# A change to a kernel

A Trainium2 kernel in Tile for eight cores. Each change is traced through the code before it is run; then its result is given, and at the end why.

## The inputs

From the reference program:

~~~python
kernel_name = 'mk_vit_tower_cls_d1_tok_img512_r4_693f46'
~~~

The reference program's inputs, by name, type and shape, before any split over the cores:

~~~text
x: bfloat16 [128, 64, 64, 128]
cls_tok: bfloat16 [1, 1, 128]
L0_tok_conv_w: bfloat16 [3, 3, 1, 128]
L0_tok_conv_b: bfloat16 [128]
L0_attn_W_proj: bfloat16 [128, 128, 4]
L0_attn_W_filt: bfloat16 [128, 128, 3]
L0_ffn_Wg: bfloat16 [128, 8]
L0_ffn_W1: bfloat16 [8, 128, 512]
L0_ffn_b1: bfloat16 [8, 512]
L0_ffn_W2: bfloat16 [8, 512, 128]
L0_ffn_b2: bfloat16 [8, 128]
L0_ffn_ln_g: bfloat16 [128]
L0_ffn_ln_b: bfloat16 [128]
L0_ffn_out_g: bfloat16 [128]
L0_ffn_out_b: bfloat16 [128]
~~~

## The kernel

This version passes the check below.

~~~python
import contextlib
import numpy as np
import concourse.bass as bass
from concourse import mybir
from concourse.libnrt import PhysicalAddress, logical_to_physical_core_id, get_dma_mask_from_physical
BF = mybir.dt.bfloat16
F32 = mybir.dt.float32
U32 = mybir.dt.uint32
ALU = mybir.AluOpType
ACTF = mybir.ActivationFunctionType
EPS = 1e-5
NPAIR = 8
BATCHES = [(0, 1), (2, 3), (4, 5), (6,), (7,)]
XPAIRS = 4
NCTX = 3
NFFN = 6
SHIFT = 0.25
def input_shard_spec():
    return {"x": (("core_a", "core_b", "hbm"), None, None, None)}
def _bf16(a):
    import ml_dtypes
    return np.ascontiguousarray(np.asarray(a, np.float64).astype(np.float32).astype(ml_dtypes.bfloat16))
def _constants():
    R = np.zeros((2, 64, 3, 2, 8))
    for i in range(2):
        for dy in range(3):
            for oy in range(8):
                lo, hi = 8 * oy - 1 + dy, 8 * oy + 6 + dy
                R[i, max(lo, 0):min(hi, 63) + 1, dy, i, oy] = 1.0 / 64
    R = R.reshape(128, 48)
    t = np.arange(64)[:, None]
    w = np.pi * (2 * np.arange(64)[None, :] + 1) / 128
    C, S = np.cos(t * w), np.sin(t * w)
    def blk(m):
        z = np.zeros((128, 128))
        z[:64, :64] = m
        z[64:, 64:] = m
        return z
    fwd = np.stack([blk(C - S), blk(C), blk(-S)], 1)
    inv = np.stack([blk((C - S).T), blk(-S.T), blk(-C.T)], 1) / 64
    half = 64
    tt = np.arange(65)[:, None]
    fr = 10000.0 ** (-np.arange(half) / half)
    phi = tt * fr[None, :]
    pe = np.concatenate([np.sin(phi), np.cos(phi)], 1)
    Gr, Gi = C.T @ pe[:64], -S.T @ pe[:64]
    dup = lambda g: np.concatenate([g, g], 0).T
    G = np.stack([dup(Gr), dup(Gi - Gr), dup(Gr + Gi),
                  np.concatenate([pe[1:], pe[1:]], 0).T,
                  np.repeat(pe[:1], 128, 0).T], 1)
    ident = np.eye(128)[:, None, :]
    cb = np.concatenate([R.reshape(128, 1, 48).reshape(128, 48), ident.reshape(128, 128),
                         fwd.reshape(128, 384), inv.reshape(128, 384)], 1)
    return _bf16(cb), np.ascontiguousarray(G.reshape(128, 640).astype(np.float32))
class Sched:
    CROSS, SAME = 0.2, 0.12
    def __init__(self):
        self.t = dict(PE=0.0, ACT=0.0, DVE=0.0, POOL=0.0, SP=0.0)
        self.written, self.read = {}, {}
        self.streams = []
        self.n = 0
    @staticmethod
    def names(aps):
        return [a if isinstance(a, str) else a.name for a in aps]
    def lag(self, ev, eng):
        t, e = ev
        if e != eng:
            return t + self.CROSS
        return t + (0.0 if e in ("PE", "SP") else self.SAME)
    def earliest(self, op):
        eng = op.eng
        s = self.t[eng]
        for n in op.ins:
            if n in self.written:
                s = max(s, self.lag(self.written[n], eng))
        for n in op.outs:
            if n in self.written:
                s = max(s, self.lag(self.written[n], eng))
            if n in self.read:
                s = max(s, self.lag(self.read[n], eng))
        return s
    def commit(self, op):
        s = self.earliest(op)
        e = s + op.dur
        print('PRED', op.eng, '%.3f %.3f' % (s, op.dur), op.outs[0] if op.outs else '-')
        self.t[op.eng] = e
        for n in op.ins:
            if e > self.read.get(n, (0, ""))[0]:
                self.read[n] = (e, op.eng)
        for n in op.outs:
            self.written[n] = (e, op.eng)
        op.fn()
    def add(self, gen, prio):
        self.streams.append([gen, prio, None, False])
    def step(self, s, value=None):
        try:
            s[2] = s[0].send(value)
        except StopIteration:
            s[2] = None
            self.streams.remove(s)
    def issue(self, s):
        for op in s[2]:
            self.commit(op)
        self.step(s)
    def run(self):
        for s in list(self.streams):
            self.step(s)
        while self.streams:
            moved = True
            while moved:
                moved = False
                for s in list(self.streams):
                    r = s[2]
                    if isinstance(r, Queue) and r.items:
                        self.step(s, r.items.pop(0))
                        moved = True
            best = None
            for s in self.streams:
                r = s[2]
                if isinstance(r, Queue):
                    continue
                if isinstance(r, Alloc):
                    if not r.pool.free:
                        continue
                    est = self.t[r.eng]
                    for n in r.ins:
                        if n in self.written:
                            est = max(est, self.lag(self.written[n], r.eng))
                    f = min(r.pool.free, key=self.free_at)
                    est = max(est, self.free_at(f) + self.CROSS)
                else:
                    est = self.earliest(r[0])
                key = (round(est, 3), s[1])
                if best is None or key < best[0]:
                    best = (key, s)
            assert best is not None, [(type(s[2]).__name__, s[1]) for s in self.streams]
            s = best[1]
            r = s[2]
            if isinstance(r, Alloc):
                f = min(r.pool.free, key=self.free_at)
                r.pool.free.remove(f)
                self.step(s, f)
                assert isinstance(s[2], list)
            self.issue(s)
    def free_at(self, tile):
        n = tile[:].name
        return max(self.read.get(n, (0, ""))[0], self.written.get(n, (0, ""))[0])
class Queue:
    def __init__(self, items=()):
        self.items = list(items)
    def put(self, v):
        self.items.append(v)
class Pool:
    def __init__(self, tiles):
        self.free = list(tiles)
    def put(self, t):
        self.free.append(t)
class Alloc:
    def __init__(self, pool, eng, *ins):
        self.pool, self.eng, self.ins = pool, eng, Sched.names(ins)
class Op:
    def __init__(self, eng, dur, outs, ins, fn):
        self.eng, self.dur, self.fn = eng, dur, fn
        self.outs, self.ins = Sched.names(outs), Sched.names(ins)
def kernel(tc, ins, outs):
    nc = tc.nc
    out = outs[0]
    x = ins["x"]
    cb_np, G_np = _constants()
    cb_d = nc.inline_tensor(cb_np, name="const_bf")
    G_d = nc.inline_tensor(G_np, name="const_g")
    PE, ACT, DVE, POOL, SP = nc.tensor, nc.scalar, nc.vector, nc.gpsimd, nc.sync
    sched = Sched()
    def size(ap):
        n = 1
        for d in ap.shape[1:]:
            n *= d
        return n
    def mm(o, lhsT, rhs, start=True, stop=True, f32=False):
        return Op("PE", max(25, size(rhs) / 1.9 * (4 if f32 else 1)) / 1000, [o], [lhsT, rhs],
                  lambda: PE.matmul(o, lhsT=lhsT, rhs=rhs, start=start, stop=stop))
    def transpose(o, i, ident):
        return Op("PE", 0.07, [o], [i], lambda: PE.transpose(o, i, ident))
    def copy(o, i):
        return [Op("ACT", (51 + 0.833 * size(o)) / 1000, [o], [i], lambda: ACT.copy(out=o, in_=i))]
    def act(o, i, func, **kw):
        return [Op("ACT", (51 + 0.833 * size(o)) / 1000, [o], [i], lambda: ACT.activation(out=o, in_=i, func=func, **kw))]
    def aps(*a):
        return [v for v in a if v is not None and not isinstance(v, (int, float))]
    def dve(name, o, dur=None, reads=(), **kw):
        n = size(o)
        ptr = any(k.startswith("scalar") and v is not None and not isinstance(v, (int, float)) for k, v in kw.items())
        rd = [v for k, v in kw.items() if k in ("in0", "in1", "in_", "in_max", "in_values", "scalar", "scalar1", "scalar2")]
        return [Op("DVE", (65 + 60 * ptr + 1.04 * n) / 1000 if dur is None else dur, [o], aps(*rd), lambda: getattr(DVE, name)(out=o, **kw))]
    def pool(name, o, dur, **kw):
        rd = [v for k, v in kw.items() if k in ("in0", "in1", "in_", "scalar1", "scalar2")]
        return [Op("POOL", dur, [o], aps(*rd), lambda: getattr(POOL, name)(out=o, **kw))]
    with contextlib.ExitStack() as es:
        cpool = es.enter_context(tc.tile_pool(name="const", bufs=1))
        ppool = es.enter_context(tc.tile_pool(name="psum", bufs=1, space=bass.MemoryType.PSUM))
        counter = [0]
        def T(shape, dtype, name):
            return cpool.tile(shape, dtype, name=name)
        def make(n, shape, dtype, name, where=cpool):
            return Pool([where.tile(shape, dtype, name=f"{name}{i}") for i in range(n)])
        ps_s = make(2, [128, 512], F32, "pss", ppool)
        ps_m = make(2, [128, 512], F32, "psm", ppool)
        ps_h = make(2, [128, 512], F32, "psh", ppool)
        ps_o = make(2, [128, 512], F32, "pso", ppool)
        xt = [T([128, 16, 128], BF, f"x{i}") for i in range(4 * XPAIRS)]
        dma = [1.1]
        def moved(tile, nbytes):
            n = tile[:].name
            dma[0] = max(dma[0], sched.read.get(n, (0, ""))[0] + 1.5) + nbytes / 330e3
            sched.written[n] = (dma[0] + 1.6, "SP")
        def load_quarter(p, q):
            t = xt[4 * (p % XPAIRS) + q]
            SP.dma_start(out=t[:], in_=x[2 * p:2 * p + 2, :, 16 * q:16 * q + 16, :].rearrange("i y x c -> (i y) x c"))
            moved(t, 128 * 4096)
        cb = T([128, 944], BF, "cb")
        ACT.dma_start(out=cb[:], in_=cb_d[:, :])
        moved(cb, 128 * 1888)
        for q in range(4):
            load_quarter(0, q)
        Rm = cb[:, 0:48]
        ident = cb[:, 48:176]
        fwd = [cb[:, 176 + 128 * k:176 + 128 * (k + 1)] for k in range(3)]
        inv = [cb[:, 560 + 128 * k:560 + 128 * (k + 1)] for k in range(3)]
        rows = T([11, 128], BF, "rows")
        ACT.dma_start(out=rows[0:9, :], in_=ins["L0_tok_conv_w"].rearrange("a b o c -> (a b o) c"))
        ACT.dma_start(out=rows[9:10, :], in_=ins["L0_ffn_ln_g"].rearrange("(o c) -> o c", o=1))
        ACT.dma_start(out=rows[10:11, :], in_=ins["L0_ffn_ln_b"].rearrange("(o c) -> o c", o=1))
        convb = T([1, 128], BF, "convb")
        ACT.dma_start(out=convb[:], in_=ins["L0_tok_conv_b"].rearrange("(o c) -> o c", o=1))
        ACT.preload_act_table(ACTF.Gelu_apprx_tanh)
        mhalf = T([128, 4], F32, "mhalf")
        POOL.memset(mhalf[:], -0.5)
        S_pool = make(NCTX, [128, 15, 16, 8], BF, "S")
        for st in S_pool.free:
            POOL.memset(st[:, 9:15], 0.0)
        b1r = T([1, 8, 512], BF, "b1r")
        POOL.dma_start(out=b1r[:], in_=ins["L0_ffn_b1"].rearrange("(o e) h -> o e h", o=1))
        Wg = T([128, 8], BF, "Wg")
        POOL.dma_start(out=Wg[:], in_=ins["L0_ffn_Wg"][:, :])
        b2 = T([8, 128], BF, "b2")
        POOL.dma_start(out=b2[:], in_=ins["L0_ffn_b2"][:, :])
        og = T([128, 128], BF, "og")
        POOL.dma_start(out=og[:], in_=ins["L0_ffn_out_g"][:].partition_broadcast(128))
        ob = T([128, 128], BF, "ob")
        POOL.dma_start(out=ob[:], in_=ins["L0_ffn_out_b"][:].partition_broadcast(128))
        iota = T([128, 8], F32, "iota")
        POOL.iota(iota[:], pattern=[[1, 8]], base=0, channel_multiplier=0, allow_small_or_imprecise_dtypes=True)
        sched.t["POOL"] = 7.0
        sched.t["ACT"] = 4.0
        Wf = T([128, 384], BF, "Wf")
        SP.dma_start(out=Wf[:], in_=ins["L0_attn_W_filt"].rearrange("w v s -> w (v s)"))
        moved(Wf, 2 ** 17)
        Wp = T([128, 512], BF, "Wp")
        SP.dma_start(out=Wp[:], in_=ins["L0_attn_W_proj"].rearrange("w v s -> w (v s)"))
        moved(Wp, 2 ** 17)
        clsb = T([128, 128], BF, "clsb")
        SP.dma_start(out=clsb[:], in_=ins["cls_tok"][0, 0, :].partition_broadcast(128))
        moved(clsb, 2 ** 16)
        G = T([128, 5, 128], F32, "G")
        SP.dma_start(out=G[:], in_=G_d[:, :].rearrange("p (f k) -> p f k", f=5))
        moved(G, 128 * 2560)
        W1 = [T([128, 4, 512], BF, f"W1_{g}") for g in range(2)]
        W2 = [T([128, 4, 4, 128], BF, f"W2_{g}") for g in range(2)]
        for g in range(2):
            e0, e1 = 4 * g, 4 * g + 4
            SP.dma_start(out=W1[g][:], in_=ins["L0_ffn_W1"][e0:e1].rearrange("e c h -> c e h"))
            moved(W1[g], 2 ** 19)
        for q in range(4):
            load_quarter(1, q)
        for g in range(2):
            e0, e1 = 4 * g, 4 * g + 4
            SP.dma_start(out=W2[g][:].rearrange("p e k d -> p e (k d)"),
                         in_=ins["L0_ffn_W2"][e0:e1].rearrange("e (p k) d -> p e (k d)", k=4))
            moved(W2[g], 2 ** 19)
        for p in range(2, XPAIRS):
            for q in range(4):
                load_quarter(p, q)
        ones = T([1, 128], BF, "ones")
        DVE.memset(ones[:], 1.0)
        ones_s = T([1, 128], BF, "ones_s")
        DVE.memset(ones_s[:], 1.0 / (128 * SHIFT))
        bgm = T([128, 128], F32, "bgm")
        DVE.memset(bgm[:], 1.0 / 128)
        sched.t["DVE"] = 1.0
        for n, t in ((rows, 4.0), (convb, 5.0), (b1r, 9.0), (Wg, 9.0), (b2, 9.0), (og, 9.0), (ob, 9.0)):
            sched.written[n[:].name] = (t, "SP")
        cols = T([128, 11], F32, "cols")
        lng, lnb = cols[:, 9:10], cols[:, 10:11]
        wk15 = T([128, 5, 3], F32, "wk15")
        diag = [T([128, 9, 128], BF, "diag0"), T([128, 6, 128], BF, "diag1")]
        diag_g = T([128, 128], BF, "diag_g")
        identf = T([128, 128], F32, "identf")
        Ff = T([128, 3, 3, 128], F32, "Ff")
        Ft = T([128, 2, 3, 128], F32, "Ft")
        Wgh = T([128, 2, 8], BF, "Wgh")
        bg = T([128, 1], F32, "bg")
        bgb = T([128, 128], BF, "bgb")
        W1f = [T([128, 512], BF, f"W1f{e}") for e in range(8)]
        Wf32 = T([128, 3, 128], F32, "Wf32")
        Wg32 = T([128, 8], F32, "Wg32")
        Wgf = T([128, 8], F32, "Wgf")
        def dg(k):
            return diag[0][:, k, :] if k < 9 else diag[1][:, k - 9, :]
        def setup_conv():
            tp = yield Alloc(ps_m, "PE", rows[:], cb[:])
            yield [mm(tp[:, 0:11], rows[:, :], ident[0:11, 0:11])]
            yield dve("tensor_copy", cols[:], in_=tp[:, 0:11])
            ps_m.put(tp)
            cw = cols[:, 0:9].rearrange("p (a b) -> p a b", b=3)
            yield dve("tensor_tensor", wk15[:, 1, :], in0=cw[:, :, 0], in1=cw[:, :, 1], op=ALU.add)
            yield dve("tensor_tensor", wk15[:, 2, :], in0=cw[:, :, 1], in1=cw[:, :, 2], op=ALU.add)
            yield dve("tensor_tensor", wk15[:, 0, :], in0=wk15[:, 1, :], in1=cw[:, :, 2], op=ALU.add)
            yield dve("tensor_copy", wk15[:, 3, :], in_=cw[:, :, 0])
            yield dve("tensor_copy", wk15[:, 4, :], in_=cw[:, :, 2])
            for k in range(15):
                yield dve("tensor_scalar", dg(k), dur=0.16, in0=ident, scalar1=wk15[:, k // 3, k % 3:k % 3 + 1], scalar2=None, op0=ALU.mult)
            yield dve("tensor_scalar", diag_g[:], dur=0.16, in0=ident, scalar1=lng, scalar2=None, op0=ALU.mult)
            yield dve("scalar_tensor_tensor", bg[:], in0=lnb, scalar=1.0 / SHIFT, in1=lng, op0=ALU.mult, op1=ALU.subtract)
            yield dve("tensor_scalar", bgm[:], in0=bgm[:], scalar1=bg[:], scalar2=None, op0=ALU.mult)
            yield dve("tensor_copy", bgb[:], in_=bgm[:])
            yield dve("tensor_copy", identf[:], in_=ident)
        def setup_filters():
            yield dve("tensor_copy", Wf32[:], in_=Wf[:].rearrange("w (v s) -> w s v", s=3))
            for f in (4, 3, 0, 1, 2):
                fp = yield Alloc(ps_m, "PE", G[:], Wf32[:])
                yield [mm(fp[:, 0:384], G[:, f, :], Wf32[:].rearrange("p s v -> p (s v)"), f32=True)]
                src = fp[:, 0:384].rearrange("p (s v) -> p s v", s=3)
                yield copy(Ff[:, :, f, :] if f < 3 else Ft[:, f - 3, :, :], src)
                ps_m.put(fp)
        def fold_w1():
            for e in range(8):
                up = yield Alloc(ps_m, "PE", W1[e // 4][:], b1r[:], bgb[:])
                group = [mm(up[:], bgb[:], W1[e // 4][:, e % 4, :], True, False),
                         mm(up[:], ones_s[:], b1r[:, e, :], False, e % 2 == 0)]
                if e % 2:
                    group.append(mm(up[:], diag_g[:], W1[e // 4][:, e % 4, :], False, True))
                yield group
                dst = W1f[e][:].rearrange("c (k p) -> c k p", k=4)
                src = up[:].rearrange("c (p k) -> c k p", k=4)
                if e % 2:
                    yield copy(dst, src)
                else:
                    yield dve("scalar_tensor_tensor", dst, in0=W1[e // 4][:, e % 4, :].rearrange("c (p k) -> c k p", k=4),
                              scalar=lng, in1=src, op0=ALU.mult, op1=ALU.add)
                ps_m.put(up)
                if e == 0:
                    yield dve("tensor_copy", Wg32[:], in_=Wg[:])
                    gp = yield Alloc(ps_m, "PE", bgm[:], Wg32[:])
                    yield [mm(gp[:, 0:8], bgm[:], Wg32[:], f32=True)]
                    yield dve("scalar_tensor_tensor", Wgf[:], in0=Wg32[:], scalar=lng, in1=gp[:, 0:8], op0=ALU.mult, op1=ALU.add)
                    ps_m.put(gp)
                    yield dve("tensor_copy", Wgh[:, 0, :], in_=Wgf[:])
                    yield dve("tensor_tensor", Wgh[:, 1, :], in0=Wgf[:], in1=Wgh[:, 0, :], op=ALU.subtract)
        fin = [T([128, 128], BF, f"fin{p}") for p in range(NPAIR)]
        recv = T([128, NPAIR, 8, 128], BF, "recv")
        Ccls = [T([128, 128], BF, f"Ccls{i}") for i in range(3)]
        class Ctx:
            pass
        def front_ctx(i):
            c = Ctx()
            for n, sh, dt in (("h", [128, 128], F32), ("st", [128, 6], F32), ("mv", [128, 2], F32), ("ve", [128, 1], F32),
                              ("r", [128, 1], F32), ("x1", [128, 128], BF), ("x1T", [128, 128], BF), ("xs", [128, 4, 128], BF),
                              ("kf", [128, 3, 128], BF), ("yt", [128, 128], BF), ("yl", [128, 128], F32)):
                setattr(c, n, T(sh, dt, f"{n}_f{i}"))
            return c
        def ffn_ctx(i):
            c = Ctx()
            for n, sh, dt in (("h2", [128, 128], F32), ("st", [128, 6], F32), ("mv", [128, 2], F32), ("ve", [128, 2], F32),
                              ("r", [128, 2], F32), ("xh", [128, 128], BF), ("xl", [128, 128], F32), ("xnT", [128, 128], BF),
                              ("top", [128, 8], F32), ("idx", [128, 8], U32), ("d", [128, 2], F32), ("th", [128, 2], F32),
                              ("eq", [128, 2, 8], F32), ("g12", [128, 2], F32), ("ga", [128, 2, 8], F32), ("gt", [128, 8], F32),
                              ("gT", [8, 128], BF), ("acc", [128, 128], F32), ("hb", [128, 128], F32), ("u", [128, 128], F32)):
                setattr(c, n, T(sh, dt, f"{n}_b{i}"))
            c.begun = Queue()
            return c
        def stats(c, src):
            yield dve("bn_stats", c.st[:], dur=0.2, in_=src)
            yield dve("bn_aggr", c.mv[:], in_=c.st[:])
        def rsqrt(c):
            yield dve("tensor_scalar", c.ve[:, 0:1], in0=c.mv[:, 1:2], scalar1=EPS, scalar2=None, op0=ALU.add)
            yield pool("tensor_tensor", c.r[:, 0:1], 0.5, in0=c.ve[:, 0:1], in1=mhalf[:, 0:1], op=ALU.pow)
        def project(c):
            yield from stats(c, c.h[:])
            yield from rsqrt(c)
            yield dve("tensor_scalar", c.x1[:], in0=c.h[:], scalar1=c.mv[:, 0:1], scalar2=c.r[:], op0=ALU.subtract, op1=ALU.mult)
            tp = yield Alloc(ps_m, "PE", c.x1[:])
            tb = tp[:].bitcast(BF)[:, 0:128]
            yield [transpose(tb, c.x1[:], ident)]
            yield copy(c.x1T[:], tb)
            ps_m.put(tp)
            pp = yield Alloc(ps_m, "PE", c.x1T[:])
            yield [mm(pp[:], c.x1T[:], Wp[:])]
            yield copy(c.xs[:], pp[:].rearrange("p (v s) -> p s v", s=4))
            ps_m.put(pp)
        def ffn_front(c):
            yield from stats(c, c.h2[:])
            yield dve("tensor_scalar", c.ve[:, 0:1], in0=c.mv[:, 1:2], scalar1=EPS, scalar2=None, op0=ALU.add)
            yield dve("tensor_scalar", c.ve[:, 1:2], in0=c.mv[:, 1:2], scalar1=1.0 + EPS, scalar2=EPS * EPS, op0=ALU.mult, op1=ALU.add)
            yield pool("tensor_tensor", c.r[:], 0.66, in0=c.ve[:], in1=mhalf[:, 0:2], op=ALU.pow)
            yield dve("tensor_scalar", c.xh[:], in0=c.h2[:], scalar1=c.mv[:, 0:1], scalar2=c.r[:, 1:2], op0=ALU.subtract, op1=ALU.mult)
            tp = yield Alloc(ps_m, "PE", c.xh[:])
            tb = tp[:].bitcast(BF)[:, 0:128]
            yield [transpose(tb, c.xh[:], ident)]
            yield act(c.xnT[:], tb, ACTF.Copy, bias=SHIFT)
            ps_m.put(tp)
            yield pool("tensor_scalar", c.xl[:], 0.76, in0=c.h2[:], scalar1=c.mv[:, 0:1], scalar2=c.r[:, 0:1], op0=ALU.subtract, op1=ALU.mult)
        def gates_of(c):
            lp = yield Alloc(ps_m, "PE", c.xnT[:], Wgh[:])
            yield [mm(lp[:, 0:8], c.xnT[:], Wgh[:, 0, :], True, False), mm(lp[:, 0:8], c.xnT[:], Wgh[:, 1, :], False, True)]
            yield dve("max", c.top[:], in_=lp[:, 0:8])
            yield dve("max_index", c.idx[:], in_max=c.top[:], in_values=lp[:, 0:8])
            ps_m.put(lp)
            yield dve("tensor_tensor", c.d[:, 0:1], in0=c.top[:, 0:1], in1=c.top[:, 1:2], op=ALU.subtract)
            yield dve("tensor_tensor", c.d[:, 1:2], in0=c.top[:, 1:2], in1=c.top[:, 0:1], op=ALU.subtract)
            yield act(c.th[:], c.d[:], ACTF.Tanh, scale=0.5)
            sh = [128, 2, 8]
            yield dve("tensor_tensor", c.eq[:], in0=c.idx[:, 0:2].unsqueeze(2).broadcast_to(sh), in1=iota[:].unsqueeze(1).broadcast_to(sh), op=ALU.is_equal)
            yield dve("tensor_scalar", c.g12[:], in0=c.th[:], scalar1=0.5, scalar2=0.5, op0=ALU.mult, op1=ALU.add)
            yield dve("tensor_tensor", c.ga[:], in0=c.eq[:], in1=c.g12[:].unsqueeze(2).broadcast_to(sh), op=ALU.mult)
            yield dve("tensor_tensor", c.gt[:], in0=c.ga[:, 0, :], in1=c.ga[:, 1, :], op=ALU.add)
            tp = yield Alloc(ps_m, "PE", c.gt[:], identf[:])
            yield [transpose(tp[0:8, 0:128], c.gt[:], identf[:])]
            yield copy(c.gT[:], tp[0:8, 0:128])
            ps_m.put(tp)
            bp = yield Alloc(ps_m, "PE", c.gT[:])
            yield [mm(bp[:, 0:128], c.gT[:], b2[:])]
            yield dve("tensor_tensor", c.acc[:], in0=bp[:, 0:128], in1=c.xl[:], op=ALU.add)
            ps_m.put(bp)
        def finish(c, dst):
            yield pool("tensor_tensor", c.hb[:], 0.38, in0=c.h2[:], in1=ob[:], op=ALU.add)
            yield from stats(c, c.acc[:])
            yield from rsqrt(c)
            yield dve("scalar_tensor_tensor", c.u[:], in0=c.acc[:], scalar=c.mv[:, 0:1], in1=og[:], op0=ALU.subtract, op1=ALU.mult)
            yield dve("scalar_tensor_tensor", dst, in0=c.u[:], scalar=c.r[:, 0:1], in1=c.hb[:], op0=ALU.mult, op1=ALU.add)
        q_sp, q_S, q_ffn, q_done, q_load = Queue(), Queue(), Queue(), Queue(), Queue()
        q_exp, q_hps, q_hT, q_o, q_fin = Queue(), Queue(), Queue(), Queue(), Queue()
        f_free, b_free = Queue([front_ctx(i) for i in range(NCTX)]), Queue([ffn_ctx(i) for i in range(NFFN)])
        hT_pool = make(4, [128, 4, 128], BF, "hT")
        def pooling():
            for p in range(NPAIR):
                for q in range(4):
                    t = xt[4 * (p % XPAIRS) + q]
                    sp = yield Alloc(ps_s, "PE", t[:], cb[:])
                    sv = sp[:, 0:288].rearrange("p (o s k) -> p o s k", o=2, s=9)
                    group = []
                    for o in range(2):
                        for xi in range(8):
                            seg = 1 if xi == 0 else (2 if xi == 7 else 0)
                            group.append(mm(sv[:, o, 3 * seg:3 * seg + 3, :].rearrange("p a b -> p (a b)"), t[:, 8 * o + xi, :], Rm,
                                            xi in (0, 1, 7), xi in (0, 6, 7)))
                    yield group
                    q_sp.put(sp)
                    if p + XPAIRS < NPAIR:
                        load_quarter(p + XPAIRS, q)
        def evacuate():
            for p in range(NPAIR):
                S = None
                for q in range(4):
                    sp = yield q_sp
                    sv = sp[:, 0:288].rearrange("p (o s k) -> p s o k", o=2, s=9)
                    if q == 0:
                        S = yield Alloc(S_pool, "ACT", sp[:])
                    yield copy(S[:, 0:9, :, 2 * q:2 * q + 2].rearrange("p s k o -> p s o k"), sv)
                    ps_s.put(sp)
                q_S.put((p, S))
        def front():
            while True:
                c = yield f_free
                item = yield q_S
                if item is None:
                    q_S.put(None)
                    return
                p, S = item
                yield pool("tensor_copy", S[:, 9:12, :, 1:8], 0.4, in_=S[:, 6:9, :, 0:7])
                yield pool("tensor_copy", S[:, 12:15, :, 0:7], 0.4, in_=S[:, 3:6, :, 1:8])
                hp = yield Alloc(ps_m, "PE", S[:], diag[0][:], diag[1][:], convb[:])
                yield [mm(hp[:, 0:128], ones[:], convb[:], True, False)] + [
                    mm(hp[:, 0:128], S[:, k, :, :].rearrange("p a b -> p (a b)"), dg(k), False, k == 14) for k in range(15)]
                S_pool.put(S)
                yield copy(c.h[:], hp[:, 0:128])
                ps_m.put(hp)
                yield from project(c)
                y = c.xs[:, 0, :]
                b = yield b_free
                for i in range(3):
                    yf = yield Alloc(ps_m, "PE", y)
                    yield [mm(yf[:, 128 * f:128 * (f + 1)], fwd[f], y) for f in range(3)]
                    yield dve("tensor_tensor", c.kf[:], in0=yf[:, 0:384].rearrange("p (f v) -> p f v", f=3), in1=Ff[:, i, :, :], op=ALU.mult)
                    ps_m.put(yf)
                    zp = yield Alloc(ps_m, "PE", c.kf[:], Ccls[i][:])
                    yield [mm(zp[:, 0:128], ident, Ccls[i][:], True, False)] + [
                        mm(zp[:, 0:128], inv[f], c.kf[:, f, :], False, f == 2) for f in range(3)]
                    if i < 2:
                        yield dve("tensor_tensor", c.yt[:], in0=zp[:, 0:128], in1=c.xs[:, i + 1, :], op=ALU.mult)
                        y = c.yt[:]
                    else:
                        yield dve("tensor_tensor", c.yl[:], in0=zp[:, 0:128], in1=c.xs[:, 3, :], op=ALU.mult)
                    ps_m.put(zp)
                yield dve("tensor_tensor", b.h2[:], in0=c.yl[:], in1=c.h[:], op=ALU.add)
                f_free.put(c)
                yield from ffn_front(b)
                q_exp.put((p, b))
                yield from gates_of(b)
                b.begun.put(p)
                if p == NPAIR - 1:
                    q_S.put(None)
        def expert_up():
            for _ in range(NPAIR):
                p, b = yield q_exp
                for e in range(8):
                    hps = yield Alloc(ps_h, "PE", b.xnT[:], W1f[e][:])
                    yield [mm(hps[:, 128 * k:128 * (k + 1)], W1f[e][:, 128 * k:128 * (k + 1)], b.xnT[:]) for k in range(4)]
                    q_hps.put((p, b, e, hps))
        def expert_act():
            for _ in range(8 * NPAIR):
                p, b, e, hps = yield q_hps
                hT = yield Alloc(hT_pool, "ACT", hps[:])
                yield act(hT[:].rearrange("p k t -> p (k t)"), hps[:], ACTF.Gelu_apprx_tanh)
                ps_h.put(hps)
                q_hT.put((p, b, e, hT))
        def expert_down():
            for _ in range(8 * NPAIR):
                p, b, e, hT = yield q_hT
                o = yield Alloc(ps_o, "PE", hT[:], W2[e // 4][:])
                yield [mm(o[:, 0:128], hT[:, k, :], W2[e // 4][:, e % 4, k, :], k == 0, k == 3) for k in range(4)]
                hT_pool.put(hT)
                q_o.put((p, b, e, o))
        def expert_sum():
            for _ in range(8 * NPAIR):
                p, b, e, o = yield q_o
                if e == 0:
                    yield b.begun
                yield dve("scalar_tensor_tensor", b.acc[:], in0=o[:, 0:128], scalar=b.gt[:, e:e + 1], in1=b.acc[:], op0=ALU.mult, op1=ALU.add)
                ps_o.put(o)
                if e == 7:
                    q_fin.put((p, b))
        def finishing():
            for _ in range(NPAIR):
                p, b = yield q_fin
                yield from finish(b, fin[p][:])
                b_free.put(b)
                q_done.put(p)
        fin_cls = T([128, 128], BF, "fin_cls")
        cf, cbk = front_ctx("c"), ffn_ctx("c")
        zc = T([128, 128], F32, "zc")
        ycn = T([128, 128], F32, "ycn")
        hTc = T([128, 8, 4], F32, "hTc")
        hgc = T([128, 8, 4], BF, "hgc")
        ocol = T([128, 1], F32, "ocol")
        q_cls = Queue()
        def cls_front():
            yield dve("tensor_copy", cf.h[:], in_=clsb[:])
            yield from project(cf)
            yc = cf.xs[:, 0, :]
            for i in range(3):
                yield dve("tensor_tensor", Ccls[i][:], in0=Ft[:, 0, i, :], in1=yc, op=ALU.mult)
                yield dve("tensor_tensor", zc[:], in0=Ft[:, 1, i, :], in1=yc, op=ALU.mult)
                yield dve("tensor_tensor", ycn[:], in0=zc[:], in1=cf.xs[:, i + 1, :], op=ALU.mult)
                yc = ycn[:]
            yield dve("tensor_tensor", cbk.h2[:], in0=cf.h[:], in1=yc, op=ALU.add)
            q_cls.put(1)
        def cls_ffn():
            yield q_cls
            c = cbk
            yield from ffn_front(c)
            yield from gates_of(c)
            hps = yield Alloc(ps_h, "PE", *[w[:] for w in W1f])
            yield [mm(hps[:, 4 * e + k:4 * e + k + 1], W1f[e][:, 128 * k:128 * (k + 1)], c.xnT[:, 0:1]) for e in range(8) for k in range(4)]
            yield act(hTc[:].rearrange("p e k -> p (e k)"), hps[:, 0:32], ACTF.Gelu_apprx_tanh)
            ps_h.put(hps)
            yield dve("tensor_tensor", hgc[:], in0=hTc[:], in1=c.gt[:].unsqueeze(2).broadcast_to([128, 8, 4]), op=ALU.mult)
            op = yield Alloc(ps_o, "PE", hgc[:], W2[0][:], W2[1][:])
            hgf = hgc[:].rearrange("p e k -> p (e k)")
            yield [mm(op[:, 0:1], W2[ek // 16][:, ek // 4 % 4, ek % 4, :], hgf[:, ek:ek + 1], ek == 0, ek == 31) for ek in range(32)]
            yield copy(ocol[:], op[:, 0:1])
            ps_o.put(op)
            op = yield Alloc(ps_o, "PE", ocol[:])
            yield [mm(op[:, 0:128], ocol[:].broadcast_to([128, 128]), identf[:], f32=True)]
            yield dve("tensor_tensor", c.acc[:], in0=op[:, 0:128], in1=c.acc[:], op=ALU.add)
            ps_o.put(op)
            yield from finish(c, fin_cls[:])
            q_cls.put(2)
        nb = len(BATCHES)
        v_in = out[:, 1:65, :].rearrange("(r m) t c -> m t r c", r=8)
        POOLE, SPE = mybir.EngineType.Pool, mybir.EngineType.SP
        order = tc.manual_schedule(engines={mybir.EngineType.PE, mybir.EngineType.Activation, mybir.EngineType.DVE, POOLE})
        with order, tc.collective(replica_groups=[list(range(8))], shared_outs=[recv[:]], sems=nb) as cc:
            def exchange(b, stores):
                pairs = BATCHES[b]
                for arm in tc.SwitchCoreId([POOLE, SPE], n=128):
                    r = arm.logical % 8
                    root = logical_to_physical_core_id(arm.logical - r, arm.node_id_4)
                    pa = PhysicalAddress.from_phys(root, node_id=arm.node_id_4)
                    if r:
                        mask = get_dma_mask_from_physical(arm.pa.phys, root)
                        for p in pairs:
                            cc.remote_dma(recv[:, p, r, :], fin[p][:], remote_sem=cc.sems[b],
                                          pid=pa.pnc, routing_id=pa.rid, dma_engine_mask=mask)
                        continue
                    if b == 0:
                        cc.wait_entry_barrier(synchronizes=[recv[:]])
                    if b == 2:
                        SP.dma_start(out=out[:, 0, :], in_=fin_cls[:])
                    for p in pairs:
                        SP.dma_start(out=out[2 * p:2 * p + 2, 1:65, :], in_=fin[p][:])
                    for sb in stores:
                        total = 0
                        for s in range(1, 8):
                            src = logical_to_physical_core_id(arm.logical + s, arm.node_id_4)
                            total += bin(get_dma_mask_from_physical(src, root)).count("1") * len(BATCHES[sb])
                        cc.wait_inc(cc.sems[sb], total, acquire=[recv[:]])
                        for p in BATCHES[sb]:
                            for i in range(2):
                                SP.dma_start(out=v_in[2 * p + i, :, 1:8, :], in_=recv[64 * i:64 * (i + 1), p, 1:8, :])
            def sending():
                for b, pairs in enumerate(BATCHES):
                    for _ in pairs:
                        yield q_done
                    if b == 2:
                        yield q_cls
                    stores = ([b - 1] if b else []) + ([b] if b == nb - 1 else [])
                    yield [Op("POOL", 1.0, [], [fin[p][:] for p in pairs], lambda: exchange(b, stores))]
            sched.add(setup_conv(), 0)
            sched.add(setup_filters(), 4)
            sched.add(cls_front(), 3)
            sched.add(fold_w1(), 5)
            for i in range(NCTX):
                sched.add(front(), 2)
            sched.add(pooling(), 6)
            sched.add(evacuate(), 1)
            sched.add(expert_sum(), 0)
            sched.add(expert_act(), 0)
            sched.add(expert_down(), 7)
            sched.add(expert_up(), 8)
            sched.add(finishing(), 0)
            sched.add(sending(), 1)
            sched.add(cls_ffn(), 5)
            sched.run()
            print("PREDICTED", sched.t)
~~~

## The check

Each version is built for the chip and then run in the instruction-level simulator with its race detector on. The run must end, and the outputs must be finite and agree with the reference within bounds. A version can fail by a data race, a semaphore race, a deadlock, NaN or inf, wrong values, a read of memory that it has not written, or a refusal by the build. The simulator fills memory that was never written with NaN and refuses most reads of bytes that still belong to an earlier tile. Tile gives a tile its slot at its first write; tiles of one tag take their slots in the order in which the code first writes them, while other ready work may be reordered; a deadlock over slots is found when the kernel is built.

## Change 1, to the kernel above

~~~diff
--- before.py
+++ after.py
@@ -13,7 +13,7 @@
 BATCHES = [(0, 1), (2, 3), (4, 5), (6,), (7,)]
 XPAIRS = 4
 NCTX = 3
-NFFN = 6
+NFFN = 8
 SHIFT = 0.25
 def input_shard_spec():
     return {"x": (("core_a", "core_b", "hbm"), None, None, None)}
@@ -91,7 +91,7 @@
             self.written[n] = (e, op.eng)
         op.fn()
     def add(self, gen, prio):
-        self.streams.append([gen, prio, None, False])
+        self.streams.append([gen, prio if isinstance(prio, list) else [prio], None])
     def step(self, s, value=None):
         try:
             s[2] = s[0].send(value)
@@ -130,10 +130,10 @@
                     est = max(est, self.free_at(f) + self.CROSS)
                 else:
                     est = self.earliest(r[0])
-                key = (round(est, 3), s[1])
+                key = (round(est, 3), s[1][0])
                 if best is None or key < best[0]:
                     best = (key, s)
-            assert best is not None, [(type(s[2]).__name__, s[1]) for s in self.streams]
+            assert best is not None, [(type(s[2]).__name__, s[1][0]) for s in self.streams]
             s = best[1]
             r = s[2]
             if isinstance(r, Alloc):
@@ -218,20 +218,21 @@
             SP.dma_start(out=t[:], in_=x[2 * p:2 * p + 2, :, 16 * q:16 * q + 16, :].rearrange("i y x c -> (i y) x c"))
             moved(t, 128 * 4096)
         cb = T([128, 944], BF, "cb")
+        rows = T([9, 128], BF, "rows")
+        rows2 = T([2, 128], BF, "rows2")
+        convb = T([1, 128], BF, "convb")
+        ACT.dma_start(out=rows[:], in_=ins["L0_tok_conv_w"].rearrange("a b o c -> (a b o) c"))
         ACT.dma_start(out=cb[:], in_=cb_d[:, :])
         moved(cb, 128 * 1888)
+        ACT.dma_start(out=convb[:], in_=ins["L0_tok_conv_b"].rearrange("(o c) -> o c", o=1))
+        ACT.dma_start(out=rows2[0:1, :], in_=ins["L0_ffn_ln_g"].rearrange("(o c) -> o c", o=1))
+        ACT.dma_start(out=rows2[1:2, :], in_=ins["L0_ffn_ln_b"].rearrange("(o c) -> o c", o=1))
         for q in range(4):
             load_quarter(0, q)
         Rm = cb[:, 0:48]
         ident = cb[:, 48:176]
         fwd = [cb[:, 176 + 128 * k:176 + 128 * (k + 1)] for k in range(3)]
         inv = [cb[:, 560 + 128 * k:560 + 128 * (k + 1)] for k in range(3)]
-        rows = T([11, 128], BF, "rows")
-        ACT.dma_start(out=rows[0:9, :], in_=ins["L0_tok_conv_w"].rearrange("a b o c -> (a b o) c"))
-        ACT.dma_start(out=rows[9:10, :], in_=ins["L0_ffn_ln_g"].rearrange("(o c) -> o c", o=1))
-        ACT.dma_start(out=rows[10:11, :], in_=ins["L0_ffn_ln_b"].rearrange("(o c) -> o c", o=1))
-        convb = T([1, 128], BF, "convb")
-        ACT.dma_start(out=convb[:], in_=ins["L0_tok_conv_b"].rearrange("(o c) -> o c", o=1))
         ACT.preload_act_table(ACTF.Gelu_apprx_tanh)
         mhalf = T([128, 4], F32, "mhalf")
         POOL.memset(mhalf[:], -0.5)
@@ -287,10 +288,11 @@
         bgm = T([128, 128], F32, "bgm")
         DVE.memset(bgm[:], 1.0 / 128)
         sched.t["DVE"] = 1.0
-        for n, t in ((rows, 4.0), (convb, 5.0), (b1r, 9.0), (Wg, 9.0), (b2, 9.0), (og, 9.0), (ob, 9.0)):
+        for n, t in ((rows, 3.0), (convb, 7.0), (rows2, 9.0), (b1r, 9.0), (Wg, 9.0), (b2, 9.0), (og, 9.0), (ob, 9.0)):
             sched.written[n[:].name] = (t, "SP")
-        cols = T([128, 11], F32, "cols")
-        lng, lnb = cols[:, 9:10], cols[:, 10:11]
+        cols = T([128, 9], F32, "cols")
+        cols2 = T([128, 2], F32, "cols2")
+        lng, lnb = cols2[:, 0:1], cols2[:, 1:2]
         wk15 = T([128, 5, 3], F32, "wk15")
         diag = [T([128, 9, 128], BF, "diag0"), T([128, 6, 128], BF, "diag1")]
         diag_g = T([128, 128], BF, "diag_g")
@@ -308,8 +310,8 @@
             return diag[0][:, k, :] if k < 9 else diag[1][:, k - 9, :]
         def setup_conv():
             tp = yield Alloc(ps_m, "PE", rows[:], cb[:])
-            yield [mm(tp[:, 0:11], rows[:, :], ident[0:11, 0:11])]
-            yield dve("tensor_copy", cols[:], in_=tp[:, 0:11])
+            yield [mm(tp[:, 0:9], rows[:, :], ident[0:9, 0:9])]
+            yield dve("tensor_copy", cols[:], in_=tp[:, 0:9])
             ps_m.put(tp)
             cw = cols[:, 0:9].rearrange("p (a b) -> p a b", b=3)
             yield dve("tensor_tensor", wk15[:, 1, :], in0=cw[:, :, 0], in1=cw[:, :, 1], op=ALU.add)
@@ -319,6 +321,10 @@
             yield dve("tensor_copy", wk15[:, 4, :], in_=cw[:, :, 2])
             for k in range(15):
                 yield dve("tensor_scalar", dg(k), dur=0.16, in0=ident, scalar1=wk15[:, k // 3, k % 3:k % 3 + 1], scalar2=None, op0=ALU.mult)
+            tp = yield Alloc(ps_m, "PE", rows2[:], cb[:])
+            yield [mm(tp[:, 0:2], rows2[:, :], ident[0:2, 0:2])]
+            yield dve("tensor_copy", cols2[:], in_=tp[:, 0:2])
+            ps_m.put(tp)
             yield dve("tensor_scalar", diag_g[:], dur=0.16, in0=ident, scalar1=lng, scalar2=None, op0=ALU.mult)
             yield dve("scalar_tensor_tensor", bg[:], in0=lnb, scalar=1.0 / SHIFT, in1=lng, op0=ALU.mult, op1=ALU.subtract)
             yield dve("tensor_scalar", bgm[:], in0=bgm[:], scalar1=bg[:], scalar2=None, op0=ALU.mult)
@@ -374,7 +380,7 @@
                               ("r", [128, 2], F32), ("xh", [128, 128], BF), ("xl", [128, 128], F32), ("xnT", [128, 128], BF),
                               ("top", [128, 8], F32), ("idx", [128, 8], U32), ("d", [128, 2], F32), ("th", [128, 2], F32),
                               ("eq", [128, 2, 8], F32), ("g12", [128, 2], F32), ("ga", [128, 2, 8], F32), ("gt", [128, 8], F32),
-                              ("gT", [8, 128], BF), ("acc", [128, 128], F32), ("hb", [128, 128], F32), ("u", [128, 128], F32)):
+                              ("gT", [8, 128], BF), ("acc", [128, 128], F32)):
                 setattr(c, n, T(sh, dt, f"{n}_b{i}"))
             c.begun = Queue()
             return c
@@ -432,11 +438,11 @@
             yield dve("tensor_tensor", c.acc[:], in0=bp[:, 0:128], in1=c.xl[:], op=ALU.add)
             ps_m.put(bp)
         def finish(c, dst):
-            yield pool("tensor_tensor", c.hb[:], 0.38, in0=c.h2[:], in1=ob[:], op=ALU.add)
+            yield pool("tensor_tensor", c.h2[:], 0.38, in0=c.h2[:], in1=ob[:], op=ALU.add)
             yield from stats(c, c.acc[:])
             yield from rsqrt(c)
-            yield dve("scalar_tensor_tensor", c.u[:], in0=c.acc[:], scalar=c.mv[:, 0:1], in1=og[:], op0=ALU.subtract, op1=ALU.mult)
-            yield dve("scalar_tensor_tensor", dst, in0=c.u[:], scalar=c.r[:, 0:1], in1=c.hb[:], op0=ALU.mult, op1=ALU.add)
+            yield dve("scalar_tensor_tensor", c.acc[:], in0=c.acc[:], scalar=c.mv[:, 0:1], in1=og[:], op0=ALU.subtract, op1=ALU.mult)
+            yield dve("scalar_tensor_tensor", dst, in0=c.acc[:], scalar=c.r[:, 0:1], in1=c.h2[:], op0=ALU.mult, op1=ALU.add)
         q_sp, q_S, q_ffn, q_done, q_load = Queue(), Queue(), Queue(), Queue(), Queue()
         q_exp, q_hps, q_hT, q_o, q_fin = Queue(), Queue(), Queue(), Queue(), Queue()
         f_free, b_free = Queue([front_ctx(i) for i in range(NCTX)]), Queue([ffn_ctx(i) for i in range(NFFN)])
@@ -468,7 +474,7 @@
                     yield copy(S[:, 0:9, :, 2 * q:2 * q + 2].rearrange("p s k o -> p s o k"), sv)
                     ps_s.put(sp)
                 q_S.put((p, S))
-        def front():
+        def front(prio):
             while True:
                 c = yield f_free
                 item = yield q_S
@@ -476,6 +482,7 @@
                     q_S.put(None)
                     return
                 p, S = item
+                prio[0] = 1 + p / 10
                 yield pool("tensor_copy", S[:, 9:12, :, 1:8], 0.4, in_=S[:, 6:9, :, 0:7])
                 yield pool("tensor_copy", S[:, 12:15, :, 0:7], 0.4, in_=S[:, 3:6, :, 1:8])
                 hp = yield Alloc(ps_m, "PE", S[:], diag[0][:], diag[1][:], convb[:])
@@ -630,15 +637,16 @@
             sched.add(cls_front(), 3)
             sched.add(fold_w1(), 5)
             for i in range(NCTX):
-                sched.add(front(), 2)
-            sched.add(pooling(), 6)
-            sched.add(evacuate(), 1)
-            sched.add(expert_sum(), 0)
-            sched.add(expert_act(), 0)
+                prio = [1]
+                sched.add(front(prio), prio)
+            sched.add(pooling(), 2)
+            sched.add(evacuate(), 0)
+            sched.add(expert_act(), 5)
+            sched.add(expert_sum(), 6)
             sched.add(expert_down(), 7)
             sched.add(expert_up(), 8)
-            sched.add(finishing(), 0)
-            sched.add(sending(), 1)
-            sched.add(cls_ffn(), 5)
+            sched.add(finishing(), 5)
+            sched.add(sending(), 0)
+            sched.add(cls_ffn(), 4)
             sched.run()
             print("PREDICTED", sched.t)
~~~

### Trace

1. Hunks in order.
 - `NFFN` 6→8: one more pair of `ffn_ctx` sets.
 - `add` stores the priority in a list; `run` reads `s[1][0]`.
 - `rows` is split into `rows` [9,128] and `rows2` [2,128]. The ACT DMAs are reordered and the assumed arrival times change.
 - `cols` is split into `cols` and `cols2`; `lng, lnb` now come from `cols2`. A second `ps_m` matmul follows the 15 diag ops.
 - `hb` and `u` are dropped; `finish` works in place in `h2` and `acc`.
 - `front(prio)` sets `prio[0] = 1 + p / 10`.
 - Priorities: pooling 6→2, evacuate 1→0, expert_act 0→5, expert_sum 0→6, finishing 0→5, sending 1→0, cls_ffn 5→4. fold_w1 stays 5.

2. Space. Padding every small tile to 128 B, one ffn context was 3328+1536 B ×7 = 34048 and is now 2304+1536 B ×9 = 34560. `rows2` and `cols2` add 384. The sum of all tiles under that padding is 210176 B: 65536 for `xt`, 16384 for `recv`, 11520 for `S`, 8192 each for `W1`, `W2`, `W1f` and `b1r`, 16384 for the front contexts, 34560 for the ffn contexts, and the rest. About 208 KiB (212992) is usable, so it fits.

3. In-place `finish`. `h2` is read earlier by `bn_stats`, `xh` and `xl`, all emitted in `ffn_front`, before `q_fin` or the CLS `finish`. `acc` is fully read by `bn_stats` before it is overwritten. Output and input patterns are identical, and Tile orders the accesses.

4. `rows2`/`cols2`. `rows2[0:1]` and `[1:2]` are both DMA-written. The matmul contracts K=2 with `ident[0:2, 0:2]`, and `cols2` is written before `diag_g`, `bg` and fold use `lng`. Legal.

5. Does `Sched` itself force a producer to be emitted before its reader? `earliest` and the `Alloc` branch both say `if n in self.written`. A tile not yet written adds no constraint. So emission order rests on estimates, with ties broken by priority and then by stream order (`key < best[0]`). Every changed priority must be tested against `Ff`, `Ccls`, `Wgh` and `W1f`.

6. Estimates up to 13 µs. `cb` arrives 3.83, the p=0 quarters by 10.19, clsb 11.18, G 12.17, W1[0] 13.76, and the p=1 quarters at 16.94, 18.53, 20.12, 21.71. The diag ops end near 9.2 and `rows2` follows. `Wf32` runs about 10.78–11.25. Front 0's `hp` follows S at 12.6, after diag: closed. Filter f=4 uses PE 12.37–13.18; `hp` 13.18–14.26.

7. `ps_m` has two banks, A and B.
 - CLS transpose 14.26 (priority 3) beats filters (4) and fold (5).
 - f=3 at 14.82 in B; CLS `pp` 15.63; its `xs` copy ends 16.67. Ft index 0 is written at 16.20, before `Ccls[0]` at 16.87: closed.
 - f=0 at 16.40; front 0 transpose 17.20; pooling p1q0 17.27; f=1 17.98; front `pp` 18.78; f=2 19.56; front `yf` 20.36.
 - The f=2 copy starts at 20.56, and front's `kf` would be ready at 20.77. The copy is emitted first, so `kf` moves to 21.13: `Ff` is closed.
 - Each time, fold ties with CLS, a filter or a front and loses.

8. Fold therefore starts at 21.13 in B (PE to 21.67). Its e=0 DVE op runs 21.873–22.531, so B is free from 22.731. Front's `zp` runs at 21.799 in A and its `yt` on DVE 22.531–22.729. `Wg32` runs 22.729–22.802. The Alloc for `gp` needs 22.802+0.2 = 23.002 and a bank.

9. CLS. The `Ccls` chain ends with `h2` at 19.58; stats, `ve`, then POOL `pow` 20.65–21.31; `xh` on DVE 21.599–21.857. The transpose takes B at 22.731, ahead of `gp`. Front's next `yf` takes A at 22.929, so both banks are gone. The copy into `c.xnT` on ACT runs 23.001–23.158 and puts B back; `xl` on POOL is estimated earlier and follows at once.

10. Two streams now want B. `gp` (fold_w1) has estimate max(23.002, 23.158+0.2) = 23.358. `lp = yield Alloc(ps_m, "PE", c.xnT[:], Wgh[:])` (cls_ffn) has xnT 23.158+0.2 and bank 23.158+0.2, also 23.358. `Wgh` is not in `written`, so it adds nothing. The tie is structural: the same ACT op sets both numbers.

11. Who wins? Before the change both were priority 5 and fold_w1 was added earlier, so `gp` went first. `Wgf` and both `Wgh` writes then came before B was free again for `lp`. After the change the keys are (23.358, 4) for cls_ffn and (23.358, 5) for fold. `lp` is issued first.

12. Consequence: `mm(lp[:, 0:8], c.xnT[:], Wgh[:, 0, :], True, False)` is emitted before `tensor_copy` into `Wgh[:, 0, :]` or the subtraction into `Wgh[:, 1, :]`. `Wgh` has no other writer. Tile tracks dependencies in traced order, so no wait on the later writes can be made. The read hits a tile never written. If it ran, the top two gates of CLS would come from NaN.

13. Remaining places. `W1f` is read by expert_up and by the CLS `hps` under the same weak rule, so it is exposed too, but later. The Python queues do not stall: every Alloc holder next yields an issuable list, and eight contexts cover eight pairs. The `exchange` wait totals are untouched.

14. Weighing. The hand estimates could be off by a few hundredths, but the deciding tie comes from one op setting both estimates, and the priority change flips it. The forecast is a read of `Wgh` before any write, met first in the CLS gate matmul. NaN would be the downstream form of the same fault.

Verdict before the run: it reads memory that it has not written, or goes out of bounds (chance of passing: 14 in 100).

### Result

The version read memory that it had not written, or went out of bounds.

~~~text
concourse.bass_interp.WorkerFailure: Worker process crashed during simulation: 1 (exit code 1), 2 (exit code 1), 3 (exit code 1), 4 (exit code 1), 5 (exit code 1), 6 (exit code 1), 7 (exit code 1), 8 (exit code 1)
Worker 1 raised RuntimeError: Attempt to read data for sbuf tensor Wgh_201 (id: 56) accessed memory that's uninitialized
(The other workers' errors are in this exception's `raised`, and on stderr.)
~~~

## Trying a fix

Steps 10 to 12 of the trace found this fault. `Wgh_201` in worker 1's message is their `Wgh`, read by the CLS `lp` matmuls. The line that flips the tie is `sched.add(cls_ffn(), 4)`. A repair can make readers wait for emission of both writes, and for `W1f` (step 13) likewise.

~~~diff
--- before.py
+++ after.py
@@ -59,4 +59,5 @@
         self.written, self.read = {}, {}
         self.streams = []
+        self.due = set()
         self.n = 0
     @staticmethod
@@ -121,5 +122,5 @@
                     continue
                 if isinstance(r, Alloc):
-                    if not r.pool.free:
+                    if not r.pool.free or self.due.intersection(r.ins):
                         continue
                     est = self.t[r.eng]
@@ -304,4 +305,5 @@
         bgb = T([128, 128], BF, "bgb")
         W1f = [T([128, 512], BF, f"W1f{e}") for e in range(8)]
+        sched.due.update(Sched.names([Wgh[:]] + [w[:] for w in W1f]))
         Wf32 = T([128, 3, 128], F32, "Wf32")
         Wg32 = T([128, 8], F32, "Wg32")
@@ -355,4 +357,5 @@
                               scalar=lng, in1=src, op0=ALU.mult, op1=ALU.add)
                 ps_m.put(up)
+                sched.due.discard(W1f[e][:].name)
                 if e == 0:
                     yield dve("tensor_copy", Wg32[:], in_=Wg[:])
@@ -363,4 +366,5 @@
                     yield dve("tensor_copy", Wgh[:, 0, :], in_=Wgf[:])
                     yield dve("tensor_tensor", Wgh[:, 1, :], in0=Wgf[:], in1=Wgh[:, 0, :], op=ALU.subtract)
+                    sched.due.discard(Wgh[:].name)
         fin = [T([128, 128], BF, f"fin{p}") for p in range(NPAIR)]
         recv = T([128, NPAIR, 8, 128], BF, "recv")
~~~

Every reader of `Wgh` and `W1f` passes an `Alloc` that names them, and that `Alloc` is now skipped until `fold_w1` has emitted the last write. Blocked streams hold no bank there, and `fold_w1` needs only `ps_m`, so no cycle arises. Space and semaphore totals stay. `Ff` still rests on estimates, but its first reads come before the failing one. A later fault that the crash hid is the remaining risk. Chance of passing: 87 in 100.

The patched version passed the check.

The run confirms that the build and check pass with `Wgh` and `W1f` held until fully emitted; not run on a chip. The patch cures the fault and keeps all of change 1, new priorities included. The `W1f` hold was not tested alone. The forecast's "Every reader" is false: the subtraction reads `Wgh[:, 0, :]` without an `Alloc`, harmlessly, after its copy. `Ff`, read by `kf`, still rests on estimates and deserves a hold too; the `Alloc` for `yf` would have to name it, since the hold acts only on an `Alloc`.

## Why change 1 failed

The deciding rule comes from the code: Tile orders accesses as traced, and `if n in self.written` lets an input not yet emitted impose no delay, so emission order is luck of the estimates. Before the change, equal priorities and the earlier `sched.add(fold_w1(), 5)` likely put `gp` ahead of `lp`. A chip would be harmed: the matmul would use stale SBUF bytes and could choose wrong gates, likely those of CLS (not run).

The trace in hindsight. Steps 9, 10 and 12 and the changed keys in step 11 decide the verdict, and they hold. Step 6's diag ops recount to an end of about 9.35, not 9.2, without effect.

Step 11's account of the passing kernel is unproven: its timeline was not recomputed. Its reason is also wrong for the second write. B is free 0.2 after `Wgf` ends, while the subtraction starts no sooner than 0.12 + 0.073 + 0.12 = 0.313 after it. What would hold `lp` back there is the 0.2 lag on the first `Wgh` copy, not the bank. The patched version does not lean on that lag: it lifts the hold after the subtraction. The step 7 chain was checked only in part.

The failing run settles that `Wgh` is read unwritten; it does not settle which stream read it. Step 13's second exposure, `W1f`, was never seen to fail; the patched version closes it, since both `Alloc` calls that precede its readers name the held tiles.

To carry over. When priorities or estimated times change in a hand-written scheduler that emits by estimated time, check for every reader whether anything besides the estimates forces its writer to be emitted first.
